# A change to a kernel

A Trainium2 kernel in raw Bass. Each change is traced through the code before it is run; then its result is given, and at the end why.

## The inputs

The reference program's inputs, by name, type and shape:

~~~text
L0_attn_hidden_states: float32 [4, 512, 256]
L0_attn_in_proj_w: float32 [1344, 256]
L0_attn_conv_w: float32 [768, 4]
L0_attn_conv_b: float32 [768]
L0_attn_dt_bias: float32 [64]
L0_attn_A_log: float32 [64]
L0_attn_D: float32 [64]
L0_attn_norm_w: float32 [512]
L0_attn_out_proj_w: float32 [256, 512]
L0_ffn_w_gate_up: float32 [2048, 256]
L0_ffn_w_proj: float32 [256, 1024]
~~~

## The kernel

This version passes the check below. Parts that the changes do not touch are left out, as marked.

~~~python
from contextlib import ExitStack
import numpy as np
import concourse.bass as bass
from concourse import mybir
F32 = mybir.dt.float32
F16 = mybir.dt.float16
BF16 = mybir.dt.bfloat16
ALU = mybir.AluOpType
ACT = mybir.ActivationFunctionType
P = 128
BATCH, SEQ, DM = 4, 512, 256
TPB = SEQ // P
TILES = BATCH * TPB
DIN, HEADS, STATE, TAPS = 512, 64, 128, 4
HD = DIN // HEADS
CONV = DIN + 2 * STATE
NCH = CONV // P
CB, CC = NCH - 2, NCH - 1
PROJ = DIN + CONV + HEADS
KT = DM // P
HID = 4 * DM
HALVES = HID // 512
HT = HID // P
GROUP = 64
EPS = 1e-5
EPS32 = float(np.finfo(np.float32).eps)
SIZES = [64, 32, 16, 8, 4, 2, 1]
LV = len(SIZES)
NSEG = LV + 1
SEG_END, SEG_START = LV - 1, LV
E_ALL, E_ONE = NSEG, NSEG + 1
ROUNDS = (NSEG + 2) // 2
DECAYS = range(2), range(2, 4), range(4, ROUNDS)
# ... lines 34 to 38 left out
NQ = KT * 2 * HALVES + HT // 2
QR = 4
ITEMS = [[("level", l) for l in range(LV)] + [("off", 0)] * (i > 0) + [("state", 0)] * (i < TPB - 1)
         for i in range(TPB)]
FLAT = [(i, kind, l) for i in range(TPB) for kind, l in ITEMS[i]]
POOL_PRE = {2, 4}
N_ITEMS = len(FLAT)
def is_pre(kind, l):
    return kind == "state" or (kind == "level" and l < LV - 1)
def on_pool(kind, l):
    return kind == "level" and l in POOL_PRE
FIRST_OF = [sum(len(x) for x in ITEMS[:i]) for i in range(TPB + 1)]
PRE_AT = [sum(is_pre(k, l) for _, k, l in FLAT[:n]) for n in range(N_ITEMS + 1)]
PREP_AT = [sum(is_pre(k, l) and on_pool(k, l) for _, k, l in FLAT[:n]) for n in range(N_ITEMS + 1)]
PREV_AT = [PRE_AT[n] - PREP_AT[n] for n in range(N_ITEMS + 1)]
POST_AT = [sum(k != "state" for _, k, _ in FLAT[:n]) for n in range(N_ITEMS + 1)]
ST_AT = [sum(k == "state" for _, k, _ in FLAT[:n]) for n in range(N_ITEMS + 1)]
ITEM_OF_PRE = [n for n in range(N_ITEMS) if is_pre(FLAT[n][1], FLAT[n][2])]
N_PREP, N_PREV, N_POST, N_ST = PREP_AT[-1], PREV_AT[-1], POST_AT[-1], ST_AT[-1]
XR, TR = 4, 5
TURN_H, DOWN = 1, 3
GATE_UP = 2
TURN_Y, MAMBA = [5, 4, 4, 4], [6, 5, 5, 5]
CB_NEXT = 5
SIDE, SHARES = 4, 5
FRONT = {(0, 0): [("turn_x", 0)], (0, 1): [("dt", 0)], (0, 2): [("gate", 0)], (0, 3): [("gate", 1), ("gate", 2)],
         (0, 4): [("gate", 3)],
         (1, 0): [("conv", 0)], (1, 1): [("conv", 1)], (1, 2): [("decays", 0)], (1, 3): [("decays", 1)],
         (1, 4): [("decays", 2)],
         (2, 0): [("conv", 2)], (2, 2): [("conv", 3)],
         (3, 0): [("conv", 4)], (3, 1): [("conv", 5)], (3, 2): [("back_x", 0), ("back_x", 1)], (3, 3): [("back_x", 2)],
         (3, 4): [("back_x", 3), ("back_b", 0)]}
def before(kind, i):
    return sum(part == kind for (tile, _), parts in FRONT.items() if tile < i for part, _ in parts)
START = [("turn_x", 0), ("dt", 0), ("gate", 0), ("gate", 1), ("weights", 0), ("gate", 2), ("gate", 3),
         ("weights", 1), ("conv", 0), ("weights", 2), ("conv", 1), ("weights", 3), ("conv", 2), ("weights", 4),
         ("conv", 3), ("weights", 5), ("conv", 4), ("weights", 6), ("conv", 5), ("weights", 7), ("back_x", 0),
         ("back_x", 1), ("weights", 8), ("back_x", 2), ("back_x", 3), ("weights", 9), ("back_b", 0), ("weights", 10),
         ("decays", 0), ("weights", 11), ("decays", 1), ("decays", 2)]
WF_IN = "wf_even_in", "wf_odd_in"
POOL_DIFF = 8
WEIGHTS_AHEAD = 3
assert [k for part, k in START if part == "weights"] == list(range(NQ))
DT_STEPS = 12
def user_before(n, ring, uses):
    if n >= ring:
        return 0, n - ring
    return 1, max(m for m in range(uses) if m % ring == n % ring)
def constants():
    k = np.arange(P)[:, None]
    r = np.arange(P)[None, :]
    seg, blk = [], []
    for s in SIZES[:-1]:
        even = (r // s) % 2 == 0
        same = k // s == r // s
        seg.append(np.where(even, same & (k > r), same & (k <= r)))
    seg += [k > r, k <= r]
    for s in SIZES:
        blk.append(((k // s) % 2 == 0) & (r // s == k // s + 1))
    return np.concatenate([k == r] + seg + [k == k + 0 * r] + blk, axis=1).astype(np.float32)
N_CONST = P * (1 + NSEG + 1 + LV)
def build(nc, x_in, wi_in, wo_in, wf_in, cw_in, cb_in, dtb_in, alog_in, d_in, nw_in, const_in, out):
    with ExitStack() as ctx:
        def sb(name, shape, dt=F32):
            return ctx.enter_context(nc.sbuf_tensor(name, shape, dt))
        def sem(name):
            return ctx.enter_context(nc.semaphore(name))
        bank = [ctx.enter_context(nc.psum_tensor(f"bank{i}", [P, 512], F32)) for i in range(8)]
        GB, UB = bank[0], bank[1]
        SCAN = [bank[2], bank[3]]
        TB = [bank[4], bank[5]]
        MB, OB = bank[6], bank[7]
        wi = sb("wi", [P, KT, PROJ])
        wo = sb("wo", [P, DIN // P, DM])
        wq = sb("wq", [P, NQ, 512], BF16)
        groups = sb("groups", [P, P], BF16)
        cst = sb("cst", [P, N_CONST])
# ... lines 116 to 123 left out
        def segm(k):
            return cst[:, P * (1 + k):P * (2 + k)]
# ... lines 126 to 142 left out
        dneg = sb("dneg", [P, TPB, HEADS])
        dexp = sb("dexp", [P, TPB, HEADS])
        dz = sb("dz", [P, TPB, HEADS])
        dw = sb("dw", [P, TPB, HEADS])
        dacc = sb("dacc", [P, TPB, HEADS])
        dt_all = sb("dt_all", [P, 2 * TPB, HEADS])
        da_all = sb("da_all", [P, TPB, HEADS])
        expo = sb("expo", [P, 2 * TPB, NSEG + 2, HEADS])
        gmask = sb("gmask", [P, 2, LV, P])
        gdiag = sb("gdiag", [P, 2])
        coef = sb("coef", [P, 2, HEADS])
        xdt = sb("xdt", [P, 2, DIN])
        src = sb("src", [P, XR, DIN])
        res = sb("res", [P, TR, DIN])
        yacc = sb("yacc", [P, 2, DIN])
        state = sb("state", [P, DIN])
        sdec = sb("sdec", [P, DIN])
        hg = sb("hg", [P, DIN])
        hgT = sb("hgT", [P, DIN])
        hgss = sb("hgss", [P, 1])
        hgv = sb("hgv", [P, 1])
        hgr = sb("hgr", [P, 2])
        tf = sb("tf", [P, 2, 512])
        gjunk = sb("gjunk", [P, P])
        hh = sb("hh", [P, 2, HID])
        h, hn = hh[:, 0, :], hh[:, 1, :]
        hss = sb("hss", [P, 1])
        hv = sb("hv", [P, 1])
        hr = sb("hr", [P, 1])
        hhiT = sb("hhiT", [P, HID], F16)
        hloT = sb("hloT", [P, HID], F16)
        wstage = hh[:].rearrange("p a (b c) -> p (a b) c", c=512)
        wabs, wscale, wpos, wneg = (
            buf[:].rearrange("p a c -> p (a c)")[:, 0:QR * 256].bitcast(BF16).rearrange("p (b c) -> p b c", c=512)
            for buf in (yacc, tf, src, res))
        dden = dneg
        fout = sb("fout", [P, 2, DM])
        names = """x0_in xr_in wi_in wo_in wf_even_in wf_odd_in small_in ident_in const_in
            groups_set mhalf_set aexp aneg_set wo_scaled
            q_cast q_abs q_sum q_scale q_pos q_neg q_dir q_hat q_diff q_done
            ln_stats ln_step ln_vareps ln_rstd ln_xn
            xnT_ps xnT_sb xhi_sb xlo_sb
            dt_ps dt_raw dt_neg dt_exp dt_step
            gate_ps gate_silu
            conv_ps conv_a conv_b conv_c conv_d conv_out
            xnat_ps xnat_sb
            seg_ps seg_exp one_exp g_ps bnat_ps bnat_sb g_diag g_masked xdt_sb coef_sb y_init
            pre_v pre_p item_ps post y_add state_decay state_new
            gu_ps ffn_silu ffn_h h_sumsq h_var h_rstd h_norm
            hT_ps hhi_sb hlo_sb ffn_ps ffn_out
            hg_sb hg_sumsq hg_var hg_rstd hgT_ps hgT_sb mamba_ps mamba_out
            out_ready out_stored""".split()
        s = {n: sem(n) for n in names}
        def heads(ap):
            return ap.rearrange("p (h q) -> p h q", q=HD)
        def decay(t4, k):
            e = expo[:, t4, k, :] if isinstance(t4, int) else \
                expo[:, bass.ds(t4, 1), k, :].rearrange("p o h -> p (o h)")
            return spread(e)
        def at_expo(bb, k, n):
            e = expo[:, 0:TPB] if isinstance(bb, int) and bb % 2 == 0 else \
                expo[:, TPB:2 * TPB] if isinstance(bb, int) else expo[:, bass.ds((bb % 2) * TPB, TPB)]
            return e[:, :, k:k + n, :].rearrange("p i k h -> p k i h")
        def spread(ap):
            return ap.unsqueeze(2).to_broadcast([P, HEADS, HD])
        def at_tile(buf, t):
            return buf[:, t, :] if isinstance(t, int) else buf[:, bass.ds(t, 1), :].rearrange("p o n -> p (o n)")
        def at_tiles(buf, t, n):
            return buf[:, t:t + n, :] if isinstance(t, int) else buf[:, bass.ds(t, n), :]
        def tokens(buf, k, t, n):
            return buf[:, k, t:t + n] if isinstance(t, int) else buf[:, k, bass.ds(t, n)]
        block = ctx.enter_context(nc.Block())
        @block.sync
        def _(sp):
            def bcast(v):
                return v.rearrange("(o n) -> o n", o=1).to_broadcast([P, HEADS])
            xr = x_in.rearrange("(t p) d -> p t d", p=P)
            sp.dma_start(xall[:, 0:TPB, :], xr[:, 0:TPB, :]).then_inc(s["x0_in"], 16)
            sp.dma_start(ident, const_in[:, 0:P]).then_inc(s["ident_in"], 16)
            sp.dma_start(wi[:], wi_in.rearrange("(k p) n -> p k n", p=P)).then_inc(s["wi_in"], 16)
            sp.dma_start(dtb[:], bcast(dtb_in)).then_inc(s["small_in"], 16)
            sp.dma_start(aneg[:], bcast(alog_in)).then_inc(s["small_in"], 16)
            sp.dma_start(convw[:], cw_in.rearrange("(c p) k -> p c k", p=P)).then_inc(s["small_in"], 16)
            sp.dma_start(convb[:], cb_in).then_inc(s["small_in"], 16)
            sp.dma_start(normw[:], nw_in).then_inc(s["small_in"], 16)
            sp.dma_start(dskip[:], bcast(d_in)).then_inc(s["small_in"], 16)
            for r in range(2):
                sp.dma_start(wstage[:, 2 * r:2 * r + 2, :], wf_in[:, 2 * r:2 * r + 2, :])\
                    .then_inc(s[WF_IN[r % 2]], 16)
            sp.dma_start(cst[:, P:N_CONST], const_in[:, P:N_CONST]).then_inc(s["const_in"], 16)
            for r in range(2, NQ // 2):
                j = 2 * r % QR
                sp.wait_ge(s["q_abs"], 2 * r + 2 - QR)
                sp.dma_start(wstage[:, j:j + 2, :], wf_in[:, 2 * r:2 * r + 2, :])\
                    .then_inc(s[WF_IN[r % 2]], 16)
            sp.dma_start(wo[:], wo_in.rearrange("(k p) n -> p k n", p=P)).then_inc(s["wo_in"], 16)
            sp.dma_start(xall[:, TPB:TILES, :], xr[:, TPB:TILES, :]).then_inc(s["xr_in"], 16)
            with sp.Fori(0, TILES) as t:
                sp.wait_ge(s["out_ready"], t + 1)
                sp.dma_start(out[bass.ds(t * P, P), :], at_tile(xall, t)).then_inc(s["out_stored"], 16)
            sp.wait_ge(s["out_stored"], 16 * TILES)
        @block.tensor
        def _(pe):
            mm = nc.tensor.matmul
            def front_a(bb):
                pe.wait_ge(s["ln_xn"], bb * TPB + TPB)
                for k in range(KT):
                    for i in range(TPB):
                        last = nc.tensor.transpose(TB[k][:, P * i:P * (i + 1)], xn[:, i, P * k:P * (k + 1)], ident)
                    last.then_inc(s["xnT_ps"], 1)
            def front_dt(bb):
                pe.wait_ge(s["xnT_sb"], bb * KT + KT)
                for i in range(TPB):
                    for k in range(KT):
                        last = mm(MB[:, HEADS * i:HEADS * (i + 1)], xnT[:, k, P * i:P * (i + 1)],
                                  wi[:, k, DIN + CONV:PROJ], start=k == 0, stop=k == KT - 1)
                last.then_inc(s["dt_ps"], 1)
            def front_gate(bb, i):
                if i >= 2:
                    pe.wait_ge(s["gate_silu"], bb * TPB + i - 1)
                for k in range(KT):
                    last = mm(bank[i % 2][:], xnT[:, k, P * i:P * (i + 1)], wi[:, k, 0:DIN],
                              start=k == 0, stop=k == KT - 1)
                last.then_inc(s["gate_ps"], 1)
            def channels(bb, c):
                if c >= 2:
                    pe.wait_ge(s["conv_d"], bb * NCH + c - 1)
                for k in range(KT):
                    last = mm(bank[c % 2][:], wi[:, k, DIN + P * c:DIN + P * (c + 1)], xnT[:, k, :],
                              start=k == 0, stop=k == KT - 1)
                last.then_inc(s["conv_ps"], 1)
            def back_x(bb, i):
                if i >= 2:
                    pe.wait_ge(s["xnat_sb"], bb * TPB + i - 1)
                for c in range(NCH - 2):
                    last = nc.tensor.transpose(TB[i % 2][:, P * c:P * (c + 1)], xcT[:, c, P * i:P * (i + 1)], ident)
                last.then_inc(s["xnat_ps"], 1)
            def back_b(bb):
                pe.wait_ge(s["xnat_sb"], bb * TPB + TPB - 1)
                for i in range(TPB):
                    last = nc.tensor.transpose(TB[0][:, P * i:P * (i + 1)], xcT[:, CB, P * i:P * (i + 1)], ident)
                last.then_inc(s["bnat_ps"], 1)
            def exponents(bb, rounds):
                da = da_all[:].rearrange("p i h -> p (i h)")
                for r in rounds:
                    if r >= 2:
                        pe.wait_ge(s["seg_exp"], bb * ROUNDS + r - 1)
                    for k in range(2 * r, min(2 * r + 2, NSEG + 1)):
                        n = TPB * HEADS * (k - 2 * r)
                        last = mm(TB[r % 2][:, n:n + TPB * HEADS], segm(k) if k < NSEG else ones, da,
                                  start=True, stop=True)
                    last.then_inc(s["seg_ps"], 1)
            def prepare(b, i):
                mm(OB[:, 0:P], xcT[:, CB, P * i:P * (i + 1)], xcT[:, CC, P * i:P * (i + 1)], start=True, stop=True)\
                    .then_inc(s["g_ps"], 1)
            def gate_up(b, i, q):
                if q == 1:
                    pe.wait_ge(s["ffn_h"], b * 2 * TPB + 2 * i + 1)
                for part, (dst, c0) in enumerate(((GB, 0), (UB, HALVES))):
                    n = 0
                    for half in (xhi, xlo):
                        for k in range(KT):
                            last = mm(dst[:], tokens(half, k, (b % 2) * SEQ + P * i, P), wq[:, 2 * HALVES * k + c0 + q, :],
                                      start=n == 0, stop=n == 2 * KT - 1)
                            n += 1
                last.then_inc(s["gu_ps"], 1)
# ... lines 309 to 336 left out
            def turn_h(t):
                pe.wait_ge(s["h_norm"], t + 1)
                for g in range(2):
                    for j in range(4):
                        c = 4 * g + j
                        last = nc.tensor.transpose(TB[g][:, P * j:P * (j + 1)], hn[:, P * c:P * (c + 1)], ident)
                    last.then_inc(s["hT_ps"], 1)
            def ffn_down(t):
                n = 0
                for g in range(2):
                    pe.wait_ge(s["hlo_sb"], 2 * t + g + 1)
                    for c in range(4 * g, 4 * g + 4):
                        for half in (hhiT, hloT):
                            last = mm(OB[:, 0:DM], half[:, P * c:P * (c + 1)],
                                      wq[:, KT * 2 * HALVES + c // 2, DM * (c % 2):DM * (c % 2 + 1)],
                                      start=n == 0, stop=n == 2 * HT - 1)
                            n += 1
                last.then_inc(s["ffn_ps"], 1)
            def turn_y(t):
                pe.wait_ge(s["hg_sb"], t + 1)
                for c in range(DIN // P):
                    last = nc.tensor.transpose(TB[0][:, P * c:P * (c + 1)], hg[:, P * c:P * (c + 1)], ident)
                last.then_inc(s["hgT_ps"], 1)
            def mamba_down(t):
                pe.wait_ge(s["hgT_sb"], t + 1)
                for c in range(DIN // P):
                    last = mm(MB[:, 0:DM], hgT[:, P * c:P * (c + 1)], wo[:, c, :], start=c == 0, stop=c == DIN // P - 1)
                last.then_inc(s["mamba_ps"], 1)
# ... lines 365 to 388 left out
            def sequence(b, first, more):
                for i in range(TPB):
                    t = b * TPB + i
                    lo, hi = FIRST_OF[i], FIRST_OF[i + 1]
                    tail = i > 0 or not first
                    if i == 0:
                        pe.wait_ge(s["conv_d"], b * NCH + NCH)
                    elif i == 1 and more:
                        pe.wait_ge(s["gate_silu"], (b + 1) * TPB + before("gate", 1))
                    elif more:
                        pe.wait_ge(s["conv_d"], (b + 1) * NCH + before("conv", i))
                    else:
                        pe.wait_ge(s["ffn_h"], t * 2)
                    gate_up(b, i, 0)
                    for n in range(lo, hi):
                        scan_item(b, n, first)
                        if n == lo + TURN_H and tail:
                            if i == 0:
                                pe.wait_ge(s["bnat_sb"], b + 1)
                            elif i == 1 and more:
                                pe.wait_ge(s["xlo_sb"], (b + 2) * KT)
                            elif i == 2 and more:
                                pe.wait_ge(s["seg_exp"], (b + 2) * ROUNDS)
                            turn_h(t - 1)
                        if n == lo + DOWN and tail:
                            pe.wait_ge(s["g_masked"], t + 1)
                            ffn_down(t - 1)
                        if n == lo + GATE_UP:
                            gate_up(b, i, 1)
                        if n == lo + TURN_Y[i] and tail:
                            if i == 0 and more:
                                side(b + 1, 0, 1, first)
                                pe.wait_ge(s["xlo_sb"], (b + 2) * KT)
                            turn_y(t - 1)
                        if n == lo + MAMBA[i] and tail:
                            if i == 0 and more:
                                pe.wait_ge(s["dt_raw"], b + 2)
                            elif i > 1 or not first:
                                pe.wait_ge(s["mamba_out"], t - 1)
                            elif more:
                                pe.wait_ge(s["dt_raw"], 2)
                            mamba_down(t - 1)
                        if more and 0 <= n - lo - SIDE < SHARES - 1 and not (i == 0 and tail and n == lo + TURN_Y[0]):
                            side(b + 1, i, n - lo - SIDE, first)
                        if n == lo + CB_NEXT and i < TPB - 1:
                            if tail:
                                pe.wait_ge(s["ffn_out"], t)
                            else:
                                pe.wait_ge(s["g_masked"], 1)
                            prepare(b, i + 1)
                    if more:
                        side(b + 1, i, SHARES - 1, first)
                if more:
                    pe.wait_ge(s["ffn_out"], (b + 1) * TPB - 1)
                    pe.wait_ge(s["conv_out"], (b + 2) * NCH)
                    prepare(b + 1, 0)
            def weights(c):
                pe.wait_ge(s["q_abs"], c + 1)
                if c >= 2:
                    pe.wait_ge(s["q_scale"], c - 1)
                mm(SCAN[c % 2][:], groups[:], wabs[:, c % QR, :], start=True, stop=True).then_inc(s["q_sum"], 1)
            pe.wait_ge(s["ident_in"], 16)
            for part, k in START:
# ... lines 452 to 481 left out
            prepare(0, 0)
            pe.wait_ge(s["q_done"], NQ)
            pe.wait_ge(s["wo_scaled"], DIN // P)
            sequence(0, True, True)
# ... lines 486 to 495 left out
        def _(act):
            def run(out_ap, in_ap, func, name, **kw):
                nc.scalar.activation(out_ap, in_ap, func, **kw).then_inc(s[name], 1)
            def front_a(bb):
                for k in range(KT):
                    act.wait_ge(s["xnT_ps"], bb * KT + k + 1)
                    run(xnT[:, k, :], TB[k][:], ACT.Copy, "xnT_sb")
                for k in range(KT):
                    run(tokens(xhi, k, (bb % 2) * SEQ, SEQ), TB[k][:], ACT.Copy, "xhi_sb", scale=XS2)
            def front_dt(bb):
                act.wait_ge(s["dt_neg"], bb + 1)
                run(dexp[:], dneg[:], ACT.Exp, "dt_exp")
            def front_gate(bb, i):
                act.wait_ge(s["gate_ps"], bb * TPB + i + 1)
                run(at_tile(sgate, (bb % 2) * TPB + i), bank[i % 2][:], ACT.Silu, "gate_silu")
            def taps(bb, c):
                act.wait_ge(s["conv_ps"], bb * NCH + c + 1)
                if c >= 2:
                    act.wait_ge(s["conv_out"], bb * NCH + c - 1)
                run(ca[:, c % 2, :], bank[c % 2][:], ACT.Identity, "conv_a",
                    scale=convw[:, c, 3:4], bias=convb[:, c:c + 1])
            def conv_silu(bb, c):
                act.wait_ge(s["conv_d"], bb * NCH + c + 1)
                run(xcT[:, c, :], ca[:, c % 2, :], ACT.Silu, "conv_out")
            def back_x(bb, i):
                act.wait_ge(s["xnat_ps"], bb * TPB + i + 1)
                run(xnat[:, i, :], TB[i % 2][:], ACT.Copy, "xnat_sb")
            def back_b(bb):
                act.wait_ge(s["bnat_ps"], bb + 1)
                run(bnat[:].rearrange("p i n -> p (i n)"), TB[0][:], ACT.Copy, "bnat_sb")
            def exponents(bb, rounds):
                for r in rounds:
                    n = min(2, NSEG + 1 - 2 * r)
                    act.wait_ge(s["seg_ps"], bb * ROUNDS + r + 1)
                    run(at_expo(bb, 2 * r, n), TB[r % 2][:, 0:n * TPB * HEADS].rearrange(
                        "p (k i h) -> p k i h", i=TPB, h=HEADS), ACT.Exp, "seg_exp")
                if r == ROUNDS - 1:
                    run(at_expo(bb, E_ONE, 1), da_all[:].unsqueeze(1), ACT.Exp, "one_exp")
            def half(b, i, q):
                t = b * TPB + i
                act.wait_ge(s["gu_ps"], t * 2 + q + 1)
                run(tf[:, q, :], GB[:], ACT.Silu, "ffn_silu", scale=1.0 / XS2)
            def norm_h(b, i):
                t = b * TPB + i
                act.wait_ge(s["ffn_h"], t * 2 + 2)
                run(hn, h, ACT.Square, "h_sumsq", accum_out=hss[:])
                act.wait_ge(s["h_sumsq"], t + 1)
                k = XS2 / HS2
                run(hv[:], hss[:], ACT.Copy, "h_var", scale=k * k / HID / XS2 ** 2, bias=EPS32 * k * k)
            def scale_h(b, i):
                t = b * TPB + i
                act.wait_ge(s["h_rstd"], t + 1)
                run(hn, h, ACT.Copy, "h_norm", scale=hr[:])
            def split_h(t):
                for g in range(2):
                    act.wait_ge(s["hT_ps"], t * 2 + g + 1)
                    run(hhiT[:, 512 * g:512 * (g + 1)], TB[g][:], ACT.Copy, "hhi_sb")
            def norm_y(t):
                act.wait_ge(s["hg_sb"], t + 1)
                run(hgT[:], hg[:], ACT.Square, "hg_sumsq", accum_out=hgss[:])
                act.wait_ge(s["hg_sumsq"], t + 1)
                run(hgv[:], hgss[:], ACT.Copy, "hg_var", scale=1.0 / DIN, bias=EPS)
            def ffn_out(t, i, behind):
                act.wait_ge(s["ffn_ps"], t + 1)
                if behind:
                    act.wait_ge(s["out_ready"], t - 1)
                run(fout[:, i % 2, :], OB[:, 0:DM], ACT.Silu, "ffn_out", scale=1.0 / HS2)
            def turn_y(t):
                act.wait_ge(s["hgT_ps"], t + 1)
                run(hgT[:], TB[0][:], ACT.Copy, "hgT_sb")
            def side(bb, i, j):
                for part, k in FRONT.get((i, j), []):
# ... lines 568 to 575 left out
                    elif part == "back_x":
                        if k == 0:
                            act.wait_ge(s["y_init"], bb * TPB)
                        back_x(bb, k)
                    elif part == "back_b":
# ... lines 581 to 583 left out
                    if part == "back_x" and k == 2:
                        act.wait_ge(s["item_ps"], bb * N_ITEMS)
                        conv_silu(bb, CC)
                for part, k in FRONT.get((i, j - 1), []):
                    if part == "conv" and k != CC:
                        conv_silu(bb, k)
            def sequence(b, first, more):
                for i in range(TPB):
                    t = b * TPB + i
                    tail = i > 0 or not first
                    half(b, i, 0)
                    if tail:
                        split_h(t - 1)
                    half(b, i, 1)
                    if tail:
                        ffn_out(t - 1, i - 1, i > 2 or not first)
                        norm_y(t - 1)
                    if i > 0:
                        turn_y(t - 1)
                    for j in range(SHARES):
                        if more:
                            side(b + 1, i, j)
                        if i == 0 and j == 0 and tail:
                            turn_y(t - 1)
                        if j == 1:
                            norm_h(b, i)
                        if j == 2:
                            scale_h(b, i)
            def weights(c):
                if c % 2 == 0:
                    act.wait_ge(s[WF_IN[c // 2 % 2]], c // 4 * 16 + 16)
                if c >= QR:
                    act.wait_ge(s["q_sum"], c - QR + 1)
                run(wq[:, c, :], wstage[:, c % QR, :], ACT.Copy, "q_cast")
                run(wabs[:, c % QR, :], wstage[:, c % QR, :], ACT.Abs, "q_abs")
            for part, k in START:
                if part == "turn_x":
                    front_a(0)
                elif part == "dt":
                    act.wait_ge(s["small_in"], 16 * 6)
                    run(aneg[:], aneg[:], ACT.Exp, "aexp")
                    front_dt(0)
                    for c in range(WEIGHTS_AHEAD):
                        weights(c)
                elif part == "gate":
                    front_gate(0, k)
                elif part == "weights" and k + WEIGHTS_AHEAD < NQ:
                    weights(k + WEIGHTS_AHEAD)
                elif part == "conv":
                    taps(0, k)
                    if k > 0:
                        conv_silu(0, k - 1)
                elif part == "back_x":
                    if k == 0:
                        conv_silu(0, CC)
                    back_x(0, k)
                elif part == "back_b":
                    back_b(0)
                elif part == "decays":
                    exponents(0, DECAYS[k])
            act.wait_ge(s["wo_in"], 16)
            for c in range(DIN // P):
                run(wo[:, c, :], wo[:, c, :], ACT.Copy, "wo_scaled", scale=normw[:, c:c + 1])
            sequence(0, True, True)
            with act.Fori(1, BATCH - 1) as b:
                sequence(b, False, True)
            sequence(BATCH - 1, False, False)
            split_h(TILES - 1)
# ... lines 652 to 655 left out
        def _(pool):
            tt = nc.gpsimd.tensor_tensor
            def rsqrt(v, r, n_var, n_rstd, count):
                pool.wait_ge(s[n_var], count)
                tt(r, v, mhalf[:, 0:v.shape[1]], ALU.pow).then_inc(s[n_rstd], 1)
            def front_a(bb):
                rsqrt(vareps[:], rstd[:], "ln_vareps", "ln_rstd", bb + 1)
            def pre(b, n, first):
                i, kind, l = FLAT[n]
                m = PRE_AT[n]
                if l == min(POOL_PRE):
                    pool.wait_ge(s["xdt_sb"], b * TPB + i + 1)
                    pool.wait_ge(s["seg_exp"], (b + 1) * ROUNDS)
                back, before = user_before(m, XR, N_PREV + N_PREP)
                if back == 0 or not first:
                    pool.wait_ge(s["item_ps"], (b - back) * N_ITEMS + ITEM_OF_PRE[before] + 1)
                tt(heads(src[:, m % XR, :]), heads(xdt[:, i % 2, :]), decay((b % 2) * TPB + i, l),
                   ALU.mult).then_inc(s["pre_p"], 1)
            def start_y(b, i):
                t = b * TPB + i
                pool.wait_ge(s["coef_sb"], t + 1)
                pool.wait_ge(s["xnat_sb"], t + 1)
                tt(heads(yacc[:, i % 2, :]), heads(xnat[:, i, :]), spread(coef[:, i % 2, :]),
                   ALU.mult).then_inc(s["y_init"], 1)
            def gate_y(t, i, gates):
                tt(hg[:], yacc[:, i % 2, :], at_tile(sgate, gates), ALU.mult).then_inc(s["hg_sb"], 1)
            def norm_y(t, i):
                rsqrt(hgv[:], hgr[:, i % 2:i % 2 + 1], "hg_var", "hg_rstd", t + 1)
            def join(t, i):
                pool.wait_ge(s["mamba_out"], t + 1)
                tt(at_tile(xall, t), at_tile(xall, t), fout[:, i % 2, :], ALU.add).then_inc(s["out_ready"], 1)
            def sequence(b, first, more):
                for i in range(TPB):
                    t = b * TPB + i
                    lo, hi = FIRST_OF[i], FIRST_OF[i + 1]
                    tail = i > 0 or not first
                    pres = [n for n in range(lo, hi) if is_pre(*FLAT[n][1:]) and on_pool(*FLAT[n][1:])]
                    pre(b, pres.pop(0), first)
                    start_y(b, i)
                    for n in range(lo, hi):
                        kind = FLAT[n][1]
                        if pres and pres[0] <= n + 2:
                            pre(b, pres.pop(0), first)
                        if n == lo + 3 and 0 < i < TPB - 1:
                            pool.wait_ge(s["state_new"], b * N_ST + i)
                            tt(heads(sdec[:]), heads(state[:]), decay((b % 2) * TPB + i, E_ALL),
                               ALU.mult).then_inc(s["state_decay"], 1)
                        if kind != "state":
                            r = POST_AT[n]
                            pool.wait_ge(s["post"], b * N_POST + r + 1)
                            if n == lo:
                                pool.wait_ge(s["y_init"], t + 1)
                            else:
                                pool.wait_ge(s["y_add"], b * N_POST + r)
                            tt(yacc[:, i % 2, :], yacc[:, i % 2, :], res[:, r % TR, :], ALU.add)\
                                .then_inc(s["y_add"], 1)
                        if n == lo and tail:
                            gate_y(t - 1, i - 1, (b % 2) * TPB + i - 1 if i > 0 else ((b + 1) % 2) * TPB + TPB - 1)
                        if n == lo + TURN_Y[i] and tail:
                            norm_y(t - 1, i - 1)
                        if n == lo + 7 and tail:
                            join(t - 1, i - 1)
                        if n == lo + 1 and i == 0 and more:
                            front_a(b + 1)
                        if n == lo + SIDE + 1:
                            rsqrt(hv[:], hr[:], "h_var", "h_rstd", t + 1)
                    pool.wait_ge(s["y_add"], b * N_POST + POST_AT[hi])
            nc.gpsimd.memset(mhalf[:], -0.5).then_inc(s["mhalf_set"], 1)
            pool.wait_ge(s["mhalf_set"], 1)
            front_a(0)
            for part, k in START:
                if part == "weights":
                    j = k % QR
                    pool.wait_ge(s["q_neg"], k + 1)
                    tt(wpos[:, j, :], wpos[:, j, :], wneg[:, j, :], ALU.subtract).then_inc(s["q_dir"], 1)
                    pool.wait_ge(s["q_dir"], k + 1)
                    tt(wpos[:, j, :], wpos[:, j, :], wscale[:, j, :], ALU.mult).then_inc(s["q_hat"], 1)
                    if k < POOL_DIFF:
                        pool.wait_ge(s["q_hat"], k + 1)
                        tt(wpos[:, j, :], wpos[:, j, :], wq[:, k, :], ALU.subtract).then_inc(s["q_diff"], 1)
            pool.wait_ge(s["xr_in"], 16)
            sequence(0, True, True)
            with pool.Fori(1, BATCH - 1) as b:
                sequence(b, False, True)
            sequence(BATCH - 1, False, False)
            gate_y(TILES - 1, TILES - 1, (BATCH - 1) % 2 * TPB + TPB - 1)
            norm_y(TILES - 1, TILES - 1)
            join(TILES - 1, TILES - 1)
        @block.vector
        def _(dve):
            v = nc.vector
            stt = v.scalar_tensor_tensor
            def front_stats(bb):
                for i in range(TPB):
                    v.bn_stats(stats[:, i, :], at_tile(xall, bb * TPB + i)).then_inc(s["ln_stats"], 1)
            def front_var(bb):
                dve.wait_ge(s["ln_stats"], bb * TPB + TPB)
                step = [0]
                def chain(ins):
                    step[0] += 1
                    ins.then_inc(s["ln_step"], 1)
                    dve.wait_ge(s["ln_step"], bb * 6 + step[0])
                mean, gap, spread_ = meanvar[:, :, 0], meanvar[:, :, 1], meanvar[:, :, 2]
                chain(v.tensor_tensor(mean, stats[:, :, 1], stats[:, :, 4], ALU.add))
                chain(v.tensor_scalar(mean, mean, 0.5, None, ALU.mult))
                chain(v.tensor_tensor(gap, stats[:, :, 1], stats[:, :, 4], ALU.subtract))
                chain(v.tensor_tensor(gap, gap, gap, ALU.mult))
                chain(v.tensor_tensor(spread_, stats[:, :, 2], stats[:, :, 5], ALU.add))
                chain(stt(spread_, gap, DM / 4.0, spread_, ALU.mult, ALU.add))
                v.tensor_scalar(vareps[:], spread_, 1.0 / DM, EPS, ALU.mult, ALU.add).then_inc(s["ln_vareps"], 1)
            def front_xn(bb):
                dve.wait_ge(s["ln_rstd"], bb + 1)
                for i in range(TPB):
                    v.tensor_scalar(xn[:, i, :], at_tile(xall, bb * TPB + i), meanvar[:, i, 0:1], rstd[:, i:i + 1],
                                    ALU.subtract, ALU.mult).then_inc(s["ln_xn"], 1)
            def front_xlo(bb):
                for k in range(KT):
                    dve.wait_ge(s["xhi_sb"], bb * KT + k + 1)
                    stt(tokens(xlo, k, (bb % 2) * SEQ, SEQ), TB[k][:], XS2, tokens(xhi, k, (bb % 2) * SEQ, SEQ),
                        ALU.mult, ALU.subtract).then_inc(s["xlo_sb"], 1)
            def front_dt(bb):
                dve.wait_ge(s["dt_ps"], bb + 1)
                v.tensor_tensor(dtraw[:], MB[:, 0:TPB * HEADS].rearrange("p (i h) -> p i h", h=HEADS),
                                dtb[:].unsqueeze(1).to_broadcast([P, TPB, HEADS]), ALU.add).then_inc(s["dt_raw"], 1)
                dve.wait_ge(s["dt_raw"], bb + 1)
                stt(dneg[:], dtraw[:], -1.0, dtraw[:], ALU.mult, ALU.min).then_inc(s["dt_neg"], 1)
            def dt_steps(bb, k0, k1):
                dt = at_tiles(dt_all, (bb % 2) * TPB, TPB)
                steps = [
                    lambda: v.tensor_scalar(dden[:], dexp[:], 2.0, None, ALU.add),
                    lambda: v.reciprocal(dden[:], dden[:]),
                    lambda: v.tensor_tensor(dz[:], dexp[:], dden[:], ALU.mult),
                    lambda: v.tensor_tensor(dw[:], dz[:], dz[:], ALU.mult),
                    lambda: v.tensor_scalar(dacc[:], dw[:], LOG1P[5], None, ALU.mult),
                    lambda: stt(dacc[:], dacc[:], LOG1P[4], dw[:], ALU.add, ALU.mult),
                    lambda: stt(dacc[:], dacc[:], LOG1P[3], dw[:], ALU.add, ALU.mult),
                    lambda: stt(dacc[:], dacc[:], LOG1P[2], dw[:], ALU.add, ALU.mult),
                    lambda: stt(dacc[:], dacc[:], LOG1P[1], dw[:], ALU.add, ALU.mult),
                    lambda: stt(dacc[:], dacc[:], LOG1P[0], dz[:], ALU.add, ALU.mult),
                    lambda: stt(dt, dtraw[:], 0.0, dacc[:], ALU.max, ALU.add),
                    lambda: v.tensor_tensor(da_all[:], dt, aneg[:].unsqueeze(1).to_broadcast([P, TPB, HEADS]),
                                            ALU.mult),
# ... lines 798 to 804 left out
            def conv_taps(bb, c):
                dve.wait_ge(s["conv_a"], bb * NCH + c + 1)
                for tap, name in ((2, "conv_b"), (1, "conv_c"), (0, "conv_d")):
                    sh = TAPS - 1 - tap
                    stt(ca[:, c % 2, sh:SEQ], bank[c % 2][:, 0:SEQ - sh], convw[:, c, tap:tap + 1],
                        ca[:, c % 2, sh:SEQ], ALU.mult, ALU.add).then_inc(s[name], 1)
                    if tap > 0:
                        dve.wait_ge(s[name], bb * NCH + c + 1)
            def prepare(b, i):
# ... lines 814 to 817 left out
                dve.wait_ge(s["g_ps"], t + 1)
                stt(gjunk[:], OB[:, 0:P], 1.0, ident, ALU.mult, ALU.mult,
                    accum_out=gdiag[:, i % 2:i % 2 + 1]).then_inc(s["g_diag"], 1)
                v.tensor_tensor(gmask[:, i % 2, :, :], OB[:, 0:P].unsqueeze(1).to_broadcast([P, LV, P]), blkm,
                                ALU.mult).then_inc(s["g_masked"], 1)
                dve.wait_ge(s["g_diag"], t + 1)
                stt(coef[:, i % 2, :], at_tile(dt_all, (b % 2) * TPB + i), gdiag[:, i % 2:i % 2 + 1], dskip[:],
                    ALU.mult, ALU.add).then_inc(s["coef_sb"], 1)
            def pre(b, n, first):
                i, kind, l = FLAT[n]
                m = PRE_AT[n]
                e = SEG_END if kind == "state" else l
                back, before = user_before(m, XR, N_PREV + N_PREP)
                if back == 0 or not first:
                    dve.wait_ge(s["item_ps"], (b - back) * N_ITEMS + ITEM_OF_PRE[before] + 1)
                v.tensor_tensor(heads(src[:, m % XR, :]), heads(xdt[:, i % 2, :]), decay((b % 2) * TPB + i, e),
                                ALU.mult).then_inc(s["pre_v"], 1)
            def half(b, i, q):
                t = b * TPB + i
                dve.wait_ge(s["ffn_silu"], t * 2 + q + 1)
                v.tensor_tensor(h[:, 512 * q:512 * (q + 1)], tf[:, q, :], UB[:], ALU.mult).then_inc(s["ffn_h"], 1)
            def split_h(t):
                for g in range(2):
                    dve.wait_ge(s["hhi_sb"], t * 2 + g + 1)
                    v.tensor_tensor(hloT[:, 512 * g:512 * (g + 1)], TB[g][:], hhiT[:, 512 * g:512 * (g + 1)],
                                    ALU.subtract).then_inc(s["hlo_sb"], 1)
            def mamba_out(t, i):
                dve.wait_ge(s["hg_rstd"], t + 1)
                dve.wait_ge(s["ffn_out"], t + 1)
                dve.wait_ge(s["mamba_ps"], t + 1)
                stt(fout[:, i % 2, :], MB[:, 0:DM], hgr[:, i % 2:i % 2 + 1], fout[:, i % 2, :],
                    ALU.mult, ALU.mult).then_inc(s["mamba_out"], 1)
            def side(bb, i, j):
                for part, k in FRONT.get((i, j), []):
                    if part == "turn_x":
                        front_xlo(bb)
                    elif part == "dt":
                        front_dt(bb)
                    elif part == "conv":
                        conv_taps(bb, k)
            def sequence(b, first, more):
                for i in range(TPB):
                    t = b * TPB + i
                    lo, hi = FIRST_OF[i], FIRST_OF[i + 1]
                    tail = i > 0 or not first
                    pres = [n for n in range(lo, hi) if is_pre(*FLAT[n][1:]) and not on_pool(*FLAT[n][1:])]
                    dve.wait_ge(s["xdt_sb"], t + 1)
                    if i == 0:
                        dve.wait_ge(s["seg_exp"], (b + 1) * ROUNDS)
                        dve.wait_ge(s["one_exp"], b + 1)
                    while pres and pres[0] <= lo + 2:
                        pre(b, pres.pop(0), first)
                    if more and i == 0:
                        front_stats(b + 1)
                    for n in range(lo, hi):
                        kind, l = FLAT[n][1:]
                        if pres and pres[0] <= n + 2:
                            pre(b, pres.pop(0), first)
                        dve.wait_ge(s["item_ps"], b * N_ITEMS + n + 1)
                        if kind == "state" and i == 0:
                            v.tensor_copy(state[:], SCAN[n % 2][:]).then_inc(s["state_new"], 1)
                        elif kind == "state":
                            dve.wait_ge(s["state_decay"], b * (N_ST - 1) + i)
                            v.tensor_tensor(state[:], SCAN[n % 2][:], sdec[:], ALU.add).then_inc(s["state_new"], 1)
                        else:
                            e = SEG_START if kind == "off" else (E_ONE if l == LV - 1 else l)
                            r = POST_AT[n]
                            back, before = user_before(r, TR, N_POST)
                            if back == 0 or not first:
                                dve.wait_ge(s["y_add"], (b - back) * N_POST + before + 1)
                            v.tensor_tensor(heads(res[:, r % TR, :]), heads(SCAN[n % 2][:]),
                                            decay((b % 2) * TPB + i, e), ALU.mult).then_inc(s["post"], 1)
                        if n == lo:
                            if tail:
                                dve.wait_ge(s["h_norm"], t)
                            half(b, i, 0)
                        if n == lo + TURN_H + 1 and tail:
                            split_h(t - 1)
                        if n == lo and i == 0 and more:
                            front_var(b + 1)
                        if n == lo + GATE_UP + 1:
                            half(b, i, 1)
                        if n == lo + GATE_UP and i == 0 and more:
                            front_xn(b + 1)
                        if n == lo + MAMBA[i] + 1 and tail:
                            mamba_out(t - 1, i - 1)
                        if n == lo + CB_NEXT + 1 and i < TPB - 1:
                            prepare(b, i + 1)
                        if more and 0 <= n - lo - SIDE < SHARES - 1:
                            side(b + 1, i, n - lo - SIDE)
                        if more and i == 1 and n < lo + 5:
                            dt_steps(b + 1, 2 + 2 * (n - lo), 4 + 2 * (n - lo))
                    if more:
                        side(b + 1, i, SHARES - 1)
                    if more and i == 0:
                        dt_steps(b + 1, 0, 2)
                if more:
                    prepare(b + 1, 0)
            above = 0.5 * (1.0 + 2.0 ** -8)
            def weight_signs(c):
                j = c % QR
                dve.wait_ge(s["q_sum"], c + 1)
                if c >= QR:
                    dve.wait_ge(s["q_done"], c - QR + 1)
                v.tensor_scalar(wscale[:, j, :], SCAN[c % 2][:], 1.0 / GROUP, 1e-8, ALU.mult, ALU.max)\
                    .then_inc(s["q_scale"], 1)
                dve.wait_ge(s["q_scale"], c + 1)
                stt(wpos[:, j, :], wscale[:, j, :], above, wq[:, c, :], ALU.mult, ALU.is_lt).then_inc(s["q_pos"], 1)
                stt(wneg[:, j, :], wscale[:, j, :], -above, wq[:, c, :], ALU.mult, ALU.is_gt).then_inc(s["q_neg"], 1)
            def weight_values(c):
                j = c % QR
                if c >= POOL_DIFF:
                    dve.wait_ge(s["q_hat"], c + 1)
                    v.tensor_tensor(wpos[:, j, :], wpos[:, j, :], wq[:, c, :], ALU.subtract).then_inc(s["q_diff"], 1)
                dve.wait_ge(s["q_diff"], c + 1)
                v.tensor_tensor(wq[:, c, :], wq[:, c, :], wpos[:, j, :], ALU.add).then_inc(s["q_done"], 1)
            v.memset(groups[:], 0.0).then_inc(s["groups_set"], 1)
            dve.wait_ge(s["groups_set"], 1)
            for g in range(P // GROUP):
                at = slice(GROUP * g, GROUP * (g + 1))
                v.memset(groups[at, at], 1.0).then_inc(s["groups_set"], 1)
            dve.wait_ge(s["x0_in"], 16)
            for part, k in START:
                if part == "turn_x":
                    front_stats(0)
                    front_var(0)
                    front_xn(0)
                    front_xlo(0)
                elif part == "dt":
                    dve.wait_ge(s["small_in"], 16 * 6)
                    front_dt(0)
                    dve.wait_ge(s["aexp"], 1)
                    v.tensor_scalar(aneg[:], aneg[:], -1.0, None, ALU.mult).then_inc(s["aneg_set"], 1)
                elif part == "gate" and k == 1:
                    dve.wait_ge(s["aneg_set"], 1)
                    dt_steps(0, 0, DT_STEPS)
                elif part == "weights":
                    weight_signs(k)
                    if k >= 2:
                        weight_values(k - 2)
                elif part == "conv":
                    conv_taps(0, k)
            dve.wait_ge(s["const_in"], 16)
            dve.wait_ge(s["xr_in"], 16)
            prepare(0, 0)
            weight_values(NQ - 2)
            weight_values(NQ - 1)
            dve.wait_ge(s["q_done"], NQ)
            sequence(0, True, True)
            with dve.Fori(1, BATCH - 1) as b:
# ... lines 968 to 971 left out
def kernel(**inputs):
# ... lines 973 to 993 left out
    for name, v in arrays.items():
        v = np.ascontiguousarray(v)
        maps[f"in_{name}"] = v
        aps.append(nc.dram_tensor(f"in_{name}", v.shape, mybir.dt.from_np(v.dtype), kind="ExternalInput").ap())
    o = nc.dram_tensor("out_0", (BATCH * SEQ, DM), F32, kind="ExternalOutput").ap()
# ... lines 999 to 1002 left out
~~~

## The check

Each version is built for the chip and then run in the instruction-level simulator with its race detector on. The run must end, and the outputs must be finite and agree with the reference within bounds. A version can fail by a data race, a semaphore race, a deadlock, NaN or inf, wrong values, a read of memory that it has not written, or a refusal by the build. The simulator fills memory that was never written with NaN and refuses most reads of bytes that still belong to an earlier tile. The race detector takes semaphore waits and drains, with what follows from them, as order. Queue order serves between TensorE's matmuls and transposes, except in the row-tile case below; on another engine it does not order a compute instruction's write after an earlier compute instruction's read, whatever the distance. It also counts as data races, when nothing orders them, two engines on one PSUM bank and 32-partition quadrant, reads included; two matmuls from different row tiles of one tiling mode into one bank and quadrant; and two Pool instructions in which different Q7 cores both read or both write the same 16 partitions, the cores being counted from each operand's start partition. A wait on an engine's compute instruction covers its earlier compute instructions. Most reads of SBUF or PSUM bytes last written under another tensor's name are refused, padding included.

## Change 1, to the kernel above

~~~diff
--- before.py
+++ after.py
@@ -172,14 +172,14 @@
         hhiT = sb("hhiT", [P, HID], F16)
         hloT = sb("hloT", [P, HID], F16)
         wstage = hh[:].rearrange("p a (b c) -> p (a b) c", c=512)
-        wabs, wscale, wpos, wneg = (
+        wabs, wscale, wbig, wsign = (
             buf[:].rearrange("p a c -> p (a c)")[:, 0:QR * 256].bitcast(BF16).rearrange("p (b c) -> p b c", c=512)
             for buf in (yacc, tf, src, res))
         dden = dneg
         fout = sb("fout", [P, 2, DM])
         names = """x0_in xr_in wi_in wo_in wf_even_in wf_odd_in small_in ident_in const_in
             groups_set mhalf_set aexp aneg_set wo_scaled
-            q_cast q_abs q_sum q_scale q_pos q_neg q_dir q_hat q_diff q_done
+            q_cast q_abs q_sign q_sum q_scale q_big q_size q_hat q_diff q_done
             ln_stats ln_step ln_vareps ln_rstd ln_xn
             xnT_ps xnT_sb xhi_sb xlo_sb
             dt_ps dt_raw dt_neg dt_exp dt_step
@@ -232,7 +232,7 @@
             sp.dma_start(cst[:, P:N_CONST], const_in[:, P:N_CONST]).then_inc(s["const_in"], 16)
             for r in range(2, NQ // 2):
                 j = 2 * r % QR
-                sp.wait_ge(s["q_abs"], 2 * r + 2 - QR)
+                sp.wait_ge(s["q_sign"], 2 * r + 2 - QR)
                 sp.dma_start(wstage[:, j:j + 2, :], wf_in[:, 2 * r:2 * r + 2, :])\
                     .then_inc(s[WF_IN[r % 2]], 16)
             sp.dma_start(wo[:], wo_in.rearrange("(k p) n -> p k n", p=P)).then_inc(s["wo_in"], 16)
@@ -613,9 +613,11 @@
                 if c % 2 == 0:
                     act.wait_ge(s[WF_IN[c // 2 % 2]], c // 4 * 16 + 16)
                 if c >= QR:
-                    act.wait_ge(s["q_sum"], c - QR + 1)
+                    act.wait_ge(s["q_big"], c - QR + 1)
+                    act.wait_ge(s["q_hat"], c - QR + 1)
                 run(wq[:, c, :], wstage[:, c % QR, :], ACT.Copy, "q_cast")
                 run(wabs[:, c % QR, :], wstage[:, c % QR, :], ACT.Abs, "q_abs")
+                run(wsign[:, c % QR, :], wstage[:, c % QR, :], ACT.Sign, "q_sign")
             for part, k in START:
                 if part == "turn_x":
                     front_a(0)
@@ -726,13 +728,13 @@
             for part, k in START:
                 if part == "weights":
                     j = k % QR
-                    pool.wait_ge(s["q_neg"], k + 1)
-                    tt(wpos[:, j, :], wpos[:, j, :], wneg[:, j, :], ALU.subtract).then_inc(s["q_dir"], 1)
-                    pool.wait_ge(s["q_dir"], k + 1)
-                    tt(wpos[:, j, :], wpos[:, j, :], wscale[:, j, :], ALU.mult).then_inc(s["q_hat"], 1)
+                    pool.wait_ge(s["q_big"], k + 1)
+                    tt(wbig[:, j, :], wbig[:, j, :], wscale[:, j, :], ALU.mult).then_inc(s["q_size"], 1)
+                    pool.wait_ge(s["q_size"], k + 1)
+                    tt(wbig[:, j, :], wbig[:, j, :], wsign[:, j, :], ALU.mult).then_inc(s["q_hat"], 1)
                     if k < POOL_DIFF:
                         pool.wait_ge(s["q_hat"], k + 1)
-                        tt(wpos[:, j, :], wpos[:, j, :], wq[:, k, :], ALU.subtract).then_inc(s["q_diff"], 1)
+                        tt(wbig[:, j, :], wbig[:, j, :], wq[:, k, :], ALU.subtract).then_inc(s["q_diff"], 1)
             pool.wait_ge(s["xr_in"], 16)
             sequence(0, True, True)
             with pool.Fori(1, BATCH - 1) as b:
@@ -922,15 +924,14 @@
                 v.tensor_scalar(wscale[:, j, :], SCAN[c % 2][:], 1.0 / GROUP, 1e-8, ALU.mult, ALU.max)\
                     .then_inc(s["q_scale"], 1)
                 dve.wait_ge(s["q_scale"], c + 1)
-                stt(wpos[:, j, :], wscale[:, j, :], above, wq[:, c, :], ALU.mult, ALU.is_lt).then_inc(s["q_pos"], 1)
-                stt(wneg[:, j, :], wscale[:, j, :], -above, wq[:, c, :], ALU.mult, ALU.is_gt).then_inc(s["q_neg"], 1)
+                stt(wbig[:, j, :], wscale[:, j, :], above, wabs[:, j, :], ALU.mult, ALU.is_lt).then_inc(s["q_big"], 1)
             def weight_values(c):
                 j = c % QR
                 if c >= POOL_DIFF:
                     dve.wait_ge(s["q_hat"], c + 1)
-                    v.tensor_tensor(wpos[:, j, :], wpos[:, j, :], wq[:, c, :], ALU.subtract).then_inc(s["q_diff"], 1)
+                    v.tensor_tensor(wbig[:, j, :], wbig[:, j, :], wq[:, c, :], ALU.subtract).then_inc(s["q_diff"], 1)
                 dve.wait_ge(s["q_diff"], c + 1)
-                v.tensor_tensor(wq[:, c, :], wq[:, c, :], wpos[:, j, :], ALU.add).then_inc(s["q_done"], 1)
+                v.tensor_tensor(wq[:, c, :], wq[:, c, :], wbig[:, j, :], ALU.add).then_inc(s["q_done"], 1)
             v.memset(groups[:], 0.0).then_inc(s["groups_set"], 1)
             dve.wait_ge(s["groups_set"], 1)
             for g in range(P // GROUP):
~~~

### Trace

1. Hunks in order.
- Views: `wpos, wneg` become `wbig, wsign`. `wbig` lies in `src` and `wsign` in `res`; `wabs` stays in `yacc` and `wscale` in `tf`. Each has 4 slots of 512 bf16.
- Names: `q_pos q_neg q_dir` go; `q_sign q_big q_size` come.
- Sync: the staging reload waits on `q_sign` instead of `q_abs`.
- ScalarE `weights(c)`: the `q_sum` wait becomes waits on `q_big` and `q_hat`, and a third activation, `ACT.Sign`, writes `wsign[:, c % QR, :]`.
- Pool: waits `q_big`, multiplies `wbig` by `wscale` (`q_size`), then by `wsign` (`q_hat`), and for k < 8 subtracts `wq` (`q_diff`).
- VectorE: one comparison, against `wabs`, replaces two against `wq`; the `weight_values` operand is renamed.

2. Views and names. `QR * 256` = 1024 fp32 gives 2048 bf16, or 4 x 512. `yacc` and `tf` hold exactly 1024 fp32, `src` and `res` more. No SBUF space is added. The semaphore count is unchanged: three out, three in. No printed line still uses an old name.

3. Does the staging reload overwrite a slot still being read? For r = 2, j = 0, Sync waits for `q_sign` >= 2, and slots 0 and 1 have then been read by Copy, Abs and Sign of c = 0 and 1. For r = 5, the last, j = 2 and the wait is for 8, so c = 6 and 7 are finished. `sp.wait_ge(s["q_sign"], 2 * r + 2 - QR)` closes this, since Sign is the last of the three reads.

4. Reuse of `wabs`. At c = 4, ScalarE waits for `q_big` >= 1. That VectorE instruction reads `wabs` slot 0 and follows `dve.wait_ge(s["q_sum"], c + 1)`, so both the PE read and the VectorE read are over. At c = 11 the wait is for 8, which is c = 7 in slot 3. Reuse is ordered.

5. Reuse of `wsign`. At c = 4 the wait is `q_hat` >= 1, and `q_hat` is raised by the Pool instruction that reads `wsign` slot 0. At c = 11 it is 8. The write after the read is ordered by `act.wait_ge(s["q_hat"], c - QR + 1)`.

6. Reuse of `wbig` and `wscale`. At c = 4 VectorE waits for `q_done` >= 1. That increment follows `q_diff` 1, which follows `q_hat` 1, which follows `q_size` 1. All reads of both slots precede it. From c = 8 the `q_diff` instruction is VectorE's own, behind its wait on `q_hat`. The chain still holds.

7. Do the new ScalarE waits make a cycle? ScalarE issues `weights(4)` at START's ("weights", 1), and needs `q_big` 1 and `q_hat` 1. These come from VectorE's `weight_signs(0)` and the Pool's k = 0, which need `q_sum` 1 and hence `q_abs` 1, issued long before. A middle trip, `weights(7)` at ("weights", 4), needs k = 3, which VectorE and Pool handle one START entry earlier. The last, `weights(11)` at ("weights", 8), needs k = 7. Each wait looks at an earlier entry, so no cycle is seen.

8. Values. The old direction was (above·scale < w) minus (-above·scale > w). The new one is (above·scale < |w|) times sign(w). `wabs` is the bf16 rounding of |w| and `wq` that of w, so the magnitudes agree. With a floor of 1e-8 on the scale, w = 0 gives 0 both ways. The arithmetic is equivalent. All new operands are in SBUF, so the Pool's lack of PSUM access is not touched.

9. `wq[c]` is no longer read in `weight_signs`, but later reads still need the cast. PE waits `pe.wait_ge(s["q_abs"], c + 1)`, and Abs follows Copy on ScalarE, so `q_sum` carries `q_cast`. The wait on `q_sum` in `weight_signs` passes it to VectorE, and `q_big` to the Pool.

10. Which wait orders the Pool's read of `wsign` after ScalarE's write? ScalarE issues Copy, Abs (`q_abs`), Sign (`q_sign`). The Pool waits for `q_big` >= k + 1, which leads back through `q_sum` to `q_abs` >= k + 1. Sign comes after Abs, so that chain stops one instruction short. The only waiter on `q_sign` is Sync. The other Pool wait, `q_size`, is its own increment.

11. Could another ScalarE wait cover Sign incidentally? ScalarE runs `weights(0)`, (1), (2) inside "dt", before `front_gate(0, 0)`. On PE, `front_gate(0, 2)` waits for `gate_silu` >= 1, which follows Sign 0 to 2, and it precedes PE's `weights(1)` in START. Thus k = 1 and k = 2 are covered by that accident. Later entries may be covered likewise, because ScalarE works three ahead; some PE START lines are left out.

12. For k = 0 the accident does not help. PE reaches `weights(0)` after `gate` 0 and 1, and `if i >= 2` gives those no `gate_silu` wait. Before `weight_signs(0)`, VectorE's printed waits on ScalarE are for `xhi_sb` and `aexp`, both raised before ScalarE's `weights(0)`. `dt_steps` is partly left out, but the `dexp` it consumes is written by `front_dt`, also before `weights(0)`. The Pool's earlier waits are `mhalf_set` and `ln_vareps`. So Sign into `wsign[:, 0, :]` and the Pool's `q_hat` multiply reading it are unordered by any printed line.

13. Would the read actually come first and meet unwritten bytes? By the Trainium skill's ScalarE page, a Sign over 512 elements takes 186 + 0.833·512, about 610 ns, less about 93 ns of overlap. The path from `q_abs` 1 runs through a matmul, two VectorE instructions and one Pool multiply, each over 512 elements. The Pool page puts a two-input multiply near 2.6 cycles per element, over 1 µs. Sign most likely lands first, so the bytes are probably right. The missing order remains and the detector goes by waits.

14. Hand-over to the main sequence. VectorE waits for `q_done` NQ, which follows the last `q_hat`, before `res` is reused. The Pool has waited for `q_big` 12 before it writes `yacc`. ScalarE's first `tf` write follows `gu_ps`, behind PE's `q_done` wait. These close.

15. Finding: the reuse waits, the values and the progress hold. The first use of `wsign` slot 0 is a read after write across ScalarE and Pool with no wait on `q_sign`. It is expected to be reported as a data race, ahead of any NaN, since timing favours the write. The residual doubt is a wait in the omitted PE or `dt_steps` lines.

Verdict before the run: it fails with a data race (chance of passing: 9 in 100).

### Result

The version failed with a data race.

~~~text
RaceCondition: Single-core race (core 0)
READ(res) without proper synchronization with prior op WRITE(res) which is Activation instruction #9, but this READ is only synchronized with Activation instructions through #8.
Prior Instruction I-1739 : ACT Activation out=[dt.bfloat16@res_set:[[5120, 128], [1, 512]]] in=[dt.float32@hh_set:[[2048, 128], [1, 512]], 0, 1, 0] func=ActivationFunctionType.Sign  update:S[q_sign]++1
Current Instruction I-2454 :  PL TensorTensor wait:S[q_size]>=1 out=[dt.bfloat16@src_set:[[4096, 128], [1, 512]]] in=[dt.bfloat16@src_set:[[4096, 128], [1, 512]], dt.bfloat16@res_set:[[5120, 128], [1, 512]]] op=AluOpType.mult  update:S[q_hat]++1
~~~

## Trying a fix

Steps 10 to 13 found this fault. The message's activation #9 is the `ACT.Sign` write into `res`, the slot-0 `wsign`; the Pool multiply waiting on `q_size` >= 1 is synchronized only through #8, the `q_abs` activation. The Pool needs its own wait on `q_sign`.

~~~diff
--- before.py
+++ after.py
@@ -732,4 +732,5 @@
                     tt(wbig[:, j, :], wbig[:, j, :], wscale[:, j, :], ALU.mult).then_inc(s["q_size"], 1)
                     pool.wait_ge(s["q_size"], k + 1)
+                    pool.wait_ge(s["q_sign"], k + 1)
                     tt(wbig[:, j, :], wbig[:, j, :], wsign[:, j, :], ALU.mult).then_inc(s["q_hat"], 1)
                     if k < POOL_DIFF:
~~~

Sign k raises `q_sign` to k + 1, so the new wait orders every `wsign` read after its write, for all 12 chunks. No cycle arises: Sign k waits only for `q_big` and `q_hat` of chunk k - 4. Through `q_hat` and `q_done` the order also reaches the later writes to `res`. No semaphore or space is added. What remains is a second fault hidden by the first, perhaps in left-out lines or in the Sign values. Chance of passing: 91 in 100.

The patched version passed the check.

The run confirms that the wait on `q_sign` orders the pair and that no deadlock follows; the patched version was not run on a chip. The patch cures the fault and gives up no part of the change. "Waits only" is false: for even chunks `act.wait_ge(s[WF_IN[c // 2 % 2]], c // 4 * 16 + 16)` waits too. Issuing Sign before Abs, with Sync back on `q_abs`, is another place to mend (not run).

## Why change 1 failed

The rule comes from the check's description: a read on one engine must be ordered after another engine's write by semaphore waits or drains, or by what follows from them, and a wait on a compute instruction covers that instruction and its engine's earlier compute instructions, not a later one.

Before the change both operands of the Pool's first instruction, `wpos` and `wneg`, were written by VectorE, and `pool.wait_ge(s["q_neg"], k + 1)` waited for the later of the two writes.

On a chip nothing enforces the order either: the Trainium skill's overview calls the engines independent, synchronized only through semaphores, and unsynced access a real hazard. By the pages' timings Sign probably lands first, so wrong values would be rare (not run).

The trace in hindsight. The forecast was right. Steps 10 and 12 decided it, and both hold. Step 7 is off in one detail: ("weights", 3) stands two entries of START before ("weights", 4), with ("conv", 2) between them; it is one `weights` entry earlier, and the conclusion stands. Recounted: four slots of 512 bf16 are 1024 fp32; the last reload, r = 5, waits for 8; c = 11 waits for 11 - 4 + 1, which is 8, the increment of c = 7; 186 + 0.833·512 is about 612 ns; 512 elements at 2.6 cycles and 1.2 GHz are about 1.1 µs.

The result settles the doubt in steps 12 and 15: no left-out PE or `dt_steps` line orders the pair for the first slot. The pass of the patched version bears out the values of step 8 and the progress of step 7. Step 11's incidental cover for later slots is not tested, since the new wait covers every slot. Step 13's timing remains an estimate.

To carry over. When an engine gains a further write after the one that a semaphore chain starts from, follow each reader's waits back to that further write or to a later compute instruction of its engine: a wait reaching only the earlier write does not cover the later one.
